# A change to a kernel

A Trainium2 kernel in raw Bass. Each change is traced through the code before it is run; then its result is given, and at the end why.

## The inputs

The reference program's inputs, by name, type and shape:

~~~text
x: float32 [3125, 64]
src: int32 [53125]
dst: int32 [53125]
edge_attr_32: float32 [53125, 32]
edge_type_3: int32 [53125]
edge_weight: float32 [53125]
L0_gnn_eps: float32 [3]
L0_gnn_W1: float32 [3, 64, 64]
L0_gnn_b1: float32 [3, 64]
L0_gnn_g1: float32 [3, 64]
L0_gnn_be1: float32 [3, 64]
L0_gnn_W2: float32 [3, 64, 64]
L0_gnn_b2: float32 [3, 64]
L0_gnn_g2: float32 [3, 64]
L0_gnn_be2: float32 [3, 64]
L0_gnn_bn_g: float32 [3, 64]
L0_gnn_bn_be: float32 [3, 64]
L1_gnn_W1: float32 [96, 128]
L1_gnn_b1: float32 [128]
L1_gnn_W2: float32 [128, 64]
L1_gnn_b2: float32 [64]
L1_gnn_W3: float32 [128, 128]
L1_gnn_b3: float32 [128]
L1_gnn_W4: float32 [128, 64]
L1_gnn_b4: float32 [64]
L2_gnn_Wl: float32 [64, 64]
L2_gnn_bl: float32 [64]
L2_gnn_Wa: float32 [32, 1]
L2_gnn_ba: float32 [1]
L2_gnn_Wd: float32 [64, 64]
L2_gnn_bd: float32 [64]
L2_gnn_Wf: float32 [192, 1]
L2_gnn_bf: float32 [1]
L3_gnn_weight: float32 [3, 64, 64]
L3_gnn_gamma: float32 [64]
L3_gnn_beta: float32 [64]
~~~

## The kernel

This version passes the check below. Parts that the changes do not touch are left out, as marked.

~~~python
import math
from contextlib import ExitStack, contextmanager
import concourse.bass as bass
from concourse import mybir
from concourse.alu_op_type import AluOpType as ALU
F32 = mybir.dt.float32
I32 = mybir.dt.int32
BF16 = mybir.dt.bfloat16
F16 = mybir.dt.float16
U16 = mybir.dt.uint16
ACT = mybir.ActivationFunctionType
AX = mybir.AxisListType.X
N = 3125
C = 64
E_EDGES = 53125
FE = 32
HID = 128
HEADS, HD = 4, 16
RELS = 3
TILE = 128
WIN = 32
NP_, NT = 125, 25
# ... lines 23 to 26 left out
BODY = 2 * HALF
T_GIVEN = -(-E_EDGES // (TILE * BODY)) * BODY
BLOCKS = -(-N // WIN)
T_SORTED = -(-(T_GIVEN + BLOCKS) // BODY) * BODY
CH = 4
NCH = -(-NT // CH)
ROW2 = C + 2 * HEADS + 2
FAR = 1 << 20
BIG = 1.0e30
# ... lines 36 to 42 stand in the diff
SLOTS = 128
SB = NT + 1
BLOCK_ROWS = SLOTS * SB
# ... lines 46 to 51 stand in the diff
P_B1, P_G1, P_BE1, P_B2, P_G2, P_BE2, P_BNG, P_BNB, P_EPS = range(0, 27, 3)
P_L1B3, P_BL, P_BD, P_GAMMA, P_BETA, P_BA, P_BF = range(27, 34)
P_WF, P_A1, P_A2, P_COLS = 34, 37, 41, 45
def cols(c):
    return slice(c * CH * NP_, min((c + 1) * CH, NT) * NP_)
def tiles(c):
    return range(c * CH, min((c + 1) * CH, NT))
class Chain:
    def __init__(self, eng, sem):
        self.eng, self.sem, self.n, self.i = eng, sem, 0, None
    def __call__(self, ins):
        ins.then_inc(self.sem, 1)
        self.n += 1
        if self.i is None:
            self.eng.wait_ge(self.sem, self.n)
        else:
            self.eng.wait_ge(self.sem, self.i * self.per + self.n)
    @contextmanager
    def loop(self, rounds, per):
        before = self.n
        with self.eng.Fori(0, rounds) as i:
            self.i, self.per = i, per
            yield i
            assert self.n == before + per, (self.n - before, per)
        self.i, self.n = None, before + per * rounds
class Carver:
    def __init__(self, whole, at=0):
        self.whole, self.at = whole, at
# ... lines 80 to 102 left out
def build(nc, I, out):
# ... lines 104 to 107 left out
    ids_out = dram("ids_out", [NT, 3, SB * SLOTS], F16)
    e1_out = dram("e1_out", [NT, SLOTS, SB * HID])
    deg_out = dram("deg_out", [2, NT, NP_])
    hot_out = dram("hot_out", [NT, SLOTS, SB * 128], BF16)
# ... lines 112 to 122 left out
    with ExitStack() as ctx:
        def sb(name, shape, dt=F32):
            return ctx.enter_context(nc.sbuf_tensor(name, shape, dt))
# ... lines 126 to 133 stand in the diff
        ones = sb("ones", [128, 128])
        zeros = sb("zeros", [128, BANK], BF16)
        prm = sb("prm", [128, P_COLS])
# ... lines 137 to 164 left out
        wz = sb("wz", [128, 4 * HID])
# ... lines 166 to 168 left out
        flag_f = sb("flag_f", [1, 2])
        flag = sb("flag", [1, 1], I32)
# ... lines 171 to 175 left out
        slot_row = keep([128, T_GIVEN], I32)
        rec_at = keep.at
        rec_in = keep([128, T_GIVEN, REC])
        rest_at = keep.at
        rk = Carver(arena, rec_at + 2 * QUARTER * REC)
        src_r, dst_r, dst_n, dst_w = (rk([128, T_GIVEN], I32) for _ in range(4))
        tile_no = rk([128, T_GIVEN], I32)
# ... lines 183 to 190 stand in the diff
        sh = Carver(arena, rest_at)
        recd = [sh([128, SB * REC]) for _ in range(2)]
        idt = [sh([128, 3, SB]) for _ in range(2)]
        idrow = [sh([3 * SB, SLOTS], F16) for _ in range(2)]
# ... lines 195 to 198 left out
        adj = [sh([128, NT, SLOTS], BF16) for _ in range(2)]
# ... lines 200 to 207 left out
        adj_in = [ring([128, NT, SLOTS], BF16) for _ in range(NA)]
# ... lines 209 to 335 left out
        vt = agg[0:HEADS, :]
        diag = work
# ... lines 338 to 344 stand in the diff
        def sem(name):
            if name in sems:
                return sems[name]
            if name not in branch_sems:
                if len(branch_sems) == len(by_branch):
                    by_branch.append(ctx.enter_context(nc.semaphore(f"branch{len(by_branch)}")))
                branch_sems[name] = by_branch[len(branch_sems)]
            return branch_sems[name]
# ... lines 353 to 363 left out
        V, A, M = nc.vector, nc.scalar.activation, nc.tensor.matmul
# ... lines 365 to 368 left out
        def norm_row(k, l, n):
            return tabn[:, 0:1, (3 * k + l) * C:(3 * k + l + 1) * C].to_broadcast([NP_, n, C])
        def half_tiles(i, h):
            return bass.ds(i * BODY + h * HALF, HALF)
# ... lines 373 to 378 stand in the diff
            loads = [(prm[:, :], I["params"]), (xt[:, :], I["x_t"]),
                     (xn[:, :, :], I["x"].rearrange("(i p) c -> p i c", p=NP_)),
                     (wgin[:, 0:3, :], I["L0_gnn_W1"].rearrange("l a b -> a l b")),
                     (wgin[:, 3:6, :], I["L0_gnn_W2"].rearrange("l a b -> a l b")),
                     (w1a, I["L1_gnn_W1"][0:C, :]), (w1b[0:FE, :], I["L1_gnn_W1"][C:C + FE, :]),
                     (w1b[FE:FE + 1, :], I["b1_row"]),
                     (w2[:, :], I["L1_gnn_W2"]), (w3a[:, :], I["L1_gnn_W3"][0:C, :]),
                     (w3b[:, :], I["L1_gnn_W3"][C:2 * C, :]), (w4[:, :], I["L1_gnn_W4"]),
                     (wl[:, :], I["L2_gnn_Wl"]), (wd[:, :], I["L2_gnn_Wd"]),
                     (wrel[:, :, :], I["L3_gnn_weight"].rearrange("r a b -> a r b")),
                     (brow[:, :], I["brow"])]
            loads += [(wz[FE * k:FE * k + FE, HID * k:HID * k + HID], I["L1_gnn_W1"][C:C + FE, :]) for k in range(4)]
            assert len(loads) == N_LOADS
            for to, of in loads:
                sp.dma_start(to, of).then_inc(sem("params"), 16)
        def block_rows(d):
            return recs[d * BLOCK_ROWS:(d + 1) * BLOCK_ROWS, :].rearrange("(p j) f -> p (j f)", j=SB)
        def sp_quarter(sp, q):
            sp.dma_start(rec_in[:, q * QUARTER:(q + 1) * QUARTER, :],
# ... lines 398 to 405 stand in the diff
            g.iota(iota_i[:, :], pattern=[[1, 128]], base=0, channel_multiplier=0).then_inc(sem("consts"), 1)
            g.iota(pidx_i[:, 0:1], pattern=[[0, 1]], base=0, channel_multiplier=1).then_inc(sem("consts"), 1)
            g.iota(tile_no, pattern=[[1, T_GIVEN]], base=0, channel_multiplier=0).then_inc(sem("consts"), 1)
# ... lines 409 to 415 stand in the diff
            d = dst_tm[0:E.ch, 0:E.nc, :]
            near = work[0:E.ch, 0, 0:E.nc, :]
            V.scalar_tensor_tensor(out=near, in0=d, scalar=float(FAR), in1=d, op0=ALU.is_lt,
                                   op1=ALU.mult).then_inc(sem("dve"), 1)
            chain.n += 1
            chain(V.tensor_reduce(base_f[0:E.ch, 0:E.nc], d, AX, ALU.min))
            chain(V.tensor_reduce(span[0:E.ch, 0:E.nc], near, AX, ALU.max))
            chain(V.tensor_tensor(span[0:E.ch, 0:E.nc], span[0:E.ch, 0:E.nc], base_f[0:E.ch, 0:E.nc],
                                  ALU.subtract))
            chain(V.tensor_scalar(base_f[0:E.ch, 0:E.nc], base_f[0:E.ch, 0:E.nc], float(N - 1), None,
                                  ALU.min))
            V.tensor_reduce(span[0:E.ch, 7:8], span[0:E.ch, 0:E.nc], AX, ALU.max)\
                .then_inc(sem("dve"), 1)
            chain.n += 1
        def dve_start(dve, chain):
            dve.wait_ge(sem("consts"), N_CONSTS)
            V.tensor_copy(iota_f[:, :], iota_i[:, :]).then_inc(sem("dve"), 1)
# ... lines 433 to 442 stand in the diff
            V.tensor_scalar(lower16, iota_f[:, :], pidx_f[:, 0:1], None, ALU.is_gt)
            chain(V.tensor_scalar(trash, pidx_f[:, 0:1], float(NT * BLOCK_ROWS), None, ALU.add))
            dve_rank(dve, chain)
        def dve_folds(dve, chain):
            dve.wait_ge(sem("params"), 16 * N_LOADS)
# ... lines 448 to 456 left out
            chain(V.tensor_tensor(fpq[:, 1:2], prm[0:C, P_WF + 1:P_WF + 2], prm[0:C, P_WF + 2:P_WF + 3],
                                  ALU.subtract))
            for k, of in ((0, fold[:, 2:5, :].rearrange("p a b -> p (a b)")), (9, prm[0:C, P_BNB:P_BNB + 3])):
                n = of.shape[1]
                chain(V.tensor_tensor(tabn[0:C, 1, k * C:(k + n) * C].rearrange("p (a b) -> p a b", b=C),
                                      ident[0:C, 0:C].unsqueeze(1).to_broadcast([C, n, C]),
                                      of.unsqueeze(2).to_broadcast([C, n, C]), ALU.mult))
# ... lines 464 to 468 left out
        def dve_rank(dve, chain):
            dve.wait_ge(sem("rank_in"), 64)
            for to, of in ((src_blk, src_r), (dst_blk, dst_r)):
                V.tensor_scalar(to, of, -float(NP_ // 2), 1.0 / NP_, ALU.add, ALU.mult).then_inc(sem("dve"), 1)
                chain.n += 1
            for step in (MAGIC, -MAGIC):
                dve.wait_ge(sem("dve"), chain.n)
                for to in (src_blk, dst_blk):
                    V.tensor_scalar(to, to, step, None, ALU.add).then_inc(sem("dve"), 1)
                    chain.n += 1
            dve.wait_ge(sem("dve"), chain.n)
            V.tensor_copy(src_h, src_blk).then_inc(sem("dve"), 1)
# ... lines 481 to 495 stand in the diff
            chain(V.tensor_tensor(test, dst_r, dst_w, ALU.is_ge))
            chain(V.tensor_reduce(broken[:, 1:2], test, AX, ALU.max))
            chain(V.scalar_tensor_tensor(out=test, in0=dst_blk, scalar=16.6, in1=tile_no, op0=ALU.mult,
                                         op1=ALU.subtract))
# ... lines 500 to 547 stand in the diff
                sp.dma_start(to, of).then_inc(sem("edges_in"), 16)
        def dve_edges(dve, chain, E):
            ch = E.ch
            b = base_f[0:ch, 0:E.nc]
            chain(V.tensor_scalar(bank_from[0:ch, 0:NB - 1], iota_f[0:ch, 1:NB], float(STEP), None, ALU.mult))
# ... lines 553 to 555 left out
            chain(V.tensor_tensor(cmp, b.unsqueeze(2).to_broadcast([ch, E.nc, NB - 1]),
                                  bank_from[0:ch, 0:NB - 1].unsqueeze(1).to_broadcast([ch, E.nc, NB - 1]), ALU.is_ge))
            chain(V.tensor_reduce(off_f[0:ch, 0:E.nc], cmp, AX, ALU.add))
            chain(V.scalar_tensor_tensor(out=off_f[0:ch, 0:E.nc], in0=off_f[0:ch, 0:E.nc], scalar=float(WIN),
                                         in1=b, op0=ALU.mult, op1=ALU.add))
            for c in range(E.nc):
                V.tensor_scalar(diag[0:ch, 0, c, 0:ch], ident[0:ch, 0:ch], base_f[0:ch, c:c + 1], None,
                                ALU.mult)
                V.tensor_scalar(diag[0:ch, 1, c, 0:ch], ident[0:ch, 0:ch], off_f[0:ch, c:c + 1], None,
# ... lines 565 to 583 left out
        def pe_edges(pe, E):
            for c in range(E.nc):
                pe.wait_ge(sem("diag_ready"), c + 1)
                M(bank(c, E.ch), ones[0:E.ch, :], diag[0:E.ch, 0, c, 0:E.ch], start=True, stop=True)
                M(bank(c, E.ch, 256)[0:1, :], ones[0:E.ch, 0:1], diag[0:E.ch, 1, c, 0:E.ch],
                  start=True, stop=True, skip_group_check=True).then_inc(sem("base_out"), 1)
        def pool_gather(pool, E, s, table, width):
            with pool.Fori(0, E.rounds) as i:
                for h in range(2):
                    pool.wait_ge(sem(f"staged{h}"), E.staged(s, i))
                    pool.sem_inc(sem("gather_started"), 1)
                    for k in range(HALF):
                        nc.gpsimd.indirect_dma_start(
                            out=rows[:, h, k, 0:width], out_offset=None, in_=table,
                            in_offset=bass.IndirectOffsetOnAxis(ap=stage[:, h, k:k + 1], axis=0))\
# ... lines 599 to 625 left out
        def dve_norm(dve, chain, q, after=None, base=None):
            base = 2 * q if base is None else base
            for part, (a, b) in enumerate(PARTS):
                if after is not None:
                    dve.wait_ge(*after(part))
# ... lines 631 to 640 left out
                dve.wait_ge(sem("ln_sd"), base + part + 1)
# ... lines 642 to 672 left out
        def ln3_root(act, part):
            a, b = PARTS3[part]
            act.wait_ge(sem("ln_var"), LN3 + part + 1)
            A(stat[:, 2, a:b], stat[:, 1, a:b], ACT.Sqrt).then_inc(sem("ln_sd"), 1)
        def ln3_end(dve, chain, part):
            a, b = PARTS3[part]
            dve.wait_ge(sem("ln_sd"), LN3 + part + 1)
# ... lines 680 to 694 left out
        def act_norm(act, q, base=None):
            base = 2 * q if base is None else base
            for part, (a, b) in enumerate(PARTS):
                act.wait_ge(sem("ln_var"), base + part + 1)
# ... lines 699 to 710 left out
        def pool_gin(pool, E):
            pool.wait_ge(sem("consts"), N_CONSTS)
# ... lines 713 to 778 left out
        def act_gin(act, E):
            act.wait_ge(sem("consts"), N_CONSTS)
# ... lines 781 to 887 left out
        def pe_edge(pe, E):
# ... lines 889 to 912 left out
            with pe.Fori(0, E.rounds) as i:
                for h in range(2):
                    at = pe_windows(pe, i, h)
                    pe.wait_ge(sem(f"attr_in{h}"), i * 16 + 16)
                    def project(p):
                        pe.wait_ge(sem("px_added"), i * 4 + (2 * h + p + 1))
                        for k in range(4 * p, 4 * p + 4):
                            ins = M(bank(7, HID, (k % 4) * HID),
                                    attr[:, h, k * TILE:(k + 1) * TILE], w1b[:, :], start=True, stop=True,
                                    skip_group_check=True)
# ... lines 923 to 954 left out
        def dve_edge(dve, chain, E):
# ... lines 956 to 987 left out
            dve_norm(dve, chain, 1, lambda part: (sem("m_ev"), (4, NCH)[part]))
        def act_edge(act, E):
# ... lines 990 to 1004 left out
            with act.Fori(0, E.rounds) as i:
                for h in range(2):
                    for p in range(2):
                        act.wait_ge(sem("px_added"), i * 4 + (2 * h + p + 2))
                        four = work[:, h, 4 * p:4 * p + 4, :]
                        A(four, four, ACT.Relu).then_inc(sem("relued"), 1)
# ... lines 1011 to 1032 left out
        def pe_made_weights(pe):
# ... lines 1034 to 1037 left out
            M(bank(7, 1, 256)[0:C, :], brow[:, 0:C], ones[0:1, 0:1], start=True, stop=True,
              skip_group_check=True).then_inc(sem("weights_made"), 1)
# ... lines 1040 to 1050 left out
            M(bank(6, C, 2 * HID)[0:NP_, :], ones[0:1, 0:NP_], brow[:, C:2 * C], start=True, stop=True,
              skip_group_check=True).then_inc(sem("weights_made"), 1)
# ... lines 1053 to 1112 left out
        def sp_att_tables(sp, E):
# ... lines 1114 to 1118 left out
            sp.dma_start(va_tab[N:N + WIN, :], I["nought"][:, 0:2 * HEADS]).then_inc(sem("va_tail"), 16)
# ... lines 1120 to 1122 left out
        def act_signs(act, chain, E):
            with chain.loop(E.rounds, 2) as i:
                for h in range(2):
                    act.wait_ge(sem(f"l_ready{h}"), i + 1)
                    A(msk[:, h], onehot[:, half_tiles(i, h), :], ACT.Copy, bias=-BIG, scale=BIG)\
                        .then_inc(sem("mask"), 1)
# ... lines 1129 to 1169 left out
        def dve_signs(dve, chain, E):
# ... lines 1171 to 1180 left out
            with chain.loop(E.rounds, 2 * HALF + 2) as i:
                for h in range(2):
# ... lines 1183 to 1199 left out
                    dve.wait_ge(sem("mask"), i * 2 + (h + 1))
                    wide = [TILE, HALF // 2, HEADS, WIN]
                    for p, done in enumerate(("l_half", f"l_ready{h}")):
                        four = slice(4 * p, 4 * p + 4)
# ... lines 1204 to 1210 left out
                    V.tensor_reduce(mxg[:, h, :], ps[:, 4 * BANK:6 * BANK].rearrange("p (a b) -> p a b", b=TILE),
                                    AX, ALU.max).then_inc(sem("l_max"), 1)
# ... lines 1213 to 1282 left out
        def pool_va(pool, E):
# ... lines 1284 to 1286 left out
            for c in range(E.nc):
                nc.gpsimd.indirect_dma_start(
                    out=winv[0:E.ch, c, :], out_offset=None, in_=va_tab,
                    in_offset=bass.IndirectOffsetOnAxis(ap=base_i[0:E.ch, c:c + 1], axis=0))\
# ... lines 1291 to 1505 left out
        def dve_rel(dve, chain, E):
# ... lines 1507 to 1538 left out
            dve_norm(dve, chain, 3, lambda part: (sem("y_ev"), (4, NCH)[part]))
# ... lines 1540 to 1551 left out
        def sp_out(sp, base=6):
            for part, (a, b) in enumerate(PARTS):
                sp.wait_ge(sem("xn_ready"), base + part + 1)
# ... lines 1555 to 1570 left out
        at_blk, first, held, before, full = (rest[:, 840 + k:841 + k] for k in range(5))
# ... lines 1572 to 1634 left out
        def act_sort(act):
            act.wait_ge(sem("consts"), N_CONSTS)
# ... lines 1637 to 1655 left out
                act.wait_ge(sem("attr_stored"), i * 16 + 16)
                A(attr_s, ps[0:FE, BANK:3 * BANK], ACT.Copy).then_inc(sem("attr_back"), 1)
            act.wait_ge(sem("attr_back"), T_SORTED // HALF + 1)
# ... lines 1659 to 1666 stand in the diff
                sp.dma_start(to, I[of]).then_inc(sem("edges_in"), 16)
            sp.wait_ge(sem("empty_ready"), 1)
# ... lines 1669 to 1671 left out
            with sp.Fori(0, T_GIVEN // HALF) as i:
                sp.wait_ge(sem("rec_free"), i + 1)
                sp.dma_start(rec[:, :, 4:RECORD], I["attr_r"][bass.ds(i * (HALF * TILE), HALF * TILE), :]
                             .rearrange("(k p) f -> p k f", p=TILE)).then_inc(sem("rec_attr"), 16)
            sp.wait_ge(sem("rec_free"), T_GIVEN // HALF + 1)
# ... lines 1677 to 1688 left out
        def pool_sort(pool):
            g = nc.gpsimd
            pool.wait_ge(sem("fb_start"), 1)
            g.memset(src_i[:, T_GIVEN:TM + BODY], 0).then_inc(sem("fb_consts"), 1)
            g.memset(rel_i[:, T_GIVEN:TM + BODY], 0).then_inc(sem("fb_consts"), 1)
            g.memset(rows[:, :, :, C:C + 1], 1.0).then_inc(sem("fb_consts"), 1)
            pool.wait_ge(sem("emptied"), 16 * (T_SORTED // HALF + 1))
            with pool.Fori(0, T_GIVEN // HALF) as i:
# ... lines 1697 to 1699 left out
                for k in range(HALF):
                    nc.gpsimd.indirect_dma_start(
                        out=records, out_offset=bass.IndirectOffsetOnAxis(ap=place_st[:, k:k + 1], axis=0),
                        in_=rec[:, k, :], in_offset=None).then_inc(sem("scattered_rec"), 16)
                pool.wait_ge(sem("scattered_rec"), i * (16 * HALF) + 16 * HALF)
                pool.sem_inc(sem("rec_free"), 1)
        def fits(eng):
            eng.wait_ge(sem("flag"), 1)
# ... lines 1708 to 1724 left out
        def act_passes(act, E):
# ... lines 1726 to 1728 left out
            act_signs(act, Chain(act, sem("act")), E)
# ... lines 1730 to 1750 left out
        def last_tile(d):
            return min((83 * d + 103) // 5, T_GIVEN - 1)
        def last_chunk(d):
            return last_tile(d) // CHUNK
        def groups(d):
# ... lines 1756 to 1772 stand in the diff
        DEGREES = 36
        STEPS = 26 * 2 + NT + 6
# ... lines 1775 to 1780 left out
        def tail_at(l, g, part):
            for i in range(NCH):
                c = NCH - 1 - i if l == 2 else i
                p = NT - 1 - tiles(c)[0] if l == 2 else tiles(c)[-1]
                if at_step(l, p) + (1 if l == 0 else 2) + part == g:
# ... lines 1786 to 1792 stand in the diff
            sp.wait_ge(sem("weights_made"), 7)
            for to, of in ((w3_rows[C:C + 1, :], b23[:, :]), (watt[C + 1:C + 2, :], batt[:, :]),
                           (xt_rows[C + 1:C + 2, :], ones[0:NT, 0:NP_]), (w1a_rows[C + 1:C + 2, :], I["b1_row"])):
                sp.dma_start(to, of).then_inc(sem("rows_in"), 16)
            ahead = 0
# ... lines 1798 to 1805 stand in the diff
                    sp.dma_start(recd[d % 2], block_rows(d)).then_inc(sem(f"block_in{d % 2}"), 16)
                    filed = (last_chunk(d) + 1) * CHUNK * REC
                    while ahead < NA and ahead + 2 <= d and (ahead + 1) * NT * SLOTS // 2 <= filed:
# ... lines 1809 to 1811 left out
                if step >= 1:
# ... lines 1813 to 1820 left out
                    sp.dma_start(ids_out[d].rearrange("k (j e) -> (k j) e", e=SLOTS), idrow[d % 2])\
# ... lines 1822 to 1854 left out
        def dve_shadow(dve, chain):
# ... lines 1856 to 1862 left out
            for step in range(STEPS):
# ... lines 1864 to 1885 left out
                if 1 <= step <= NT:
# ... lines 1887 to 1890 left out
                    ends = idrow[d % 2][0:SB, :]
# ... lines 1892 to 1912 left out
        def pe_shadow(pe):
            for c in range(NCH):
                pe_y(pe, -1, c, c)
            for step in range(STEPS):
                if step < NT:
# ... lines 1918 to 1929 left out
                    for g in range(7):
# ... lines 1931 to 1934 left out
                        for k, j in enumerate(sb_tiles(g)):
                            to = bank(4 + n % 2, SLOTS, k * SLOTS)
                            ins = M(to, hot_s[d % 2][:, j, :], hot_d[d % 2][:, j, :], start=True, stop=j != d,
                                    skip_group_check=True)
                            if j == d:
                                ins = M(to, hot_s[d % 2][:, NT, :], hot_d[d % 2][:, NT, :], start=False, stop=True,
                                        skip_group_check=True)
# ... lines 1942 to 1992 left out
        def act_shadow(act):
# ... lines 1994 to 1996 left out
            for step in range(STEPS):
                if step < NT:
# ... lines 1999 to 2008 left out
                    A(idrow[d % 2], bank(0, SLOTS)[0:3 * SB, :], ACT.Copy).then_inc(sem("ids_turned"), 1)
# ... lines 2010 to 2100 left out
        def pe_y(pe, l, i, c):
            if l < 0:
                if c == 0:
                    pe.wait_ge(sem("params"), 16 * N_LOADS)
# ... lines 2105 to 2129 left out
        def dve_low(dve, l, i, c):
            n = (l + 1) * NCH + i
            dve.wait_ge(sem("y_mid"), n + 1)
            V.tensor_tensor(y_parts(l, c)[:, :, 2 * C:3 * C], y_rest[:, 0:chunk(c), :], y_parts(l, c)[:, :, C:2 * C],
                            ALU.subtract).then_inc(sem("y_low"), 1)
# ... lines 2135 to 2202 left out
        def pe_degrees(pe):
            pe.wait_ge(sem("deg_made"), 1)
            nc.tensor.transpose(bank(5, NP_)[0:2 * NT, :], deg[:, 2:4, :].rearrange("p k i -> p (k i)"),
                                ident[0:NP_, 0:NP_]).then_inc(sem("deg_turned"), 1)
# ... lines 2207 to 2256 left out
        def pe_edge2(pe):
# ... lines 2258 to 2273 left out
            for step in range(E_STEPS):
                if step < G7:
# ... lines 2276 to 2280 left out
                    for k, j in enumerate(groups(d)[g]):
                        for piece in range(PIECES):
                            ins = M(bank(step % 4, HID, k * HID), src_hot[d % 2][0:NP_, j * SLOTS:(j + 1) * SLOTS],
                                    px[:, block_of(d, j), piece, :], start=piece == 0, stop=piece == 2,
                                    skip_group_check=True)
# ... lines 2286 to 2335 left out
        def dve_split(dve, bank_of, high, mid, low, left):
            for c in range(NCH):
                at = slice(c * CH, c * CH + chunk(c))
                dve.wait_ge(sem("tab_high"), c + 1)
                V.tensor_tensor(left(c), bank_of(c), high(at), ALU.subtract).then_inc(sem("tab_left"), 1)
                dve.wait_ge(sem("tab_mid"), c + 1)
                V.tensor_tensor(low(at), left(c), mid(at), ALU.subtract).then_inc(sem("tab_low"), 1)
# ... lines 2343 to 2473 left out
        def tables_att(dve, d):
# ... lines 2475 to 2479 left out
            V.tensor_scalar(hot_st[d % HS], row_s, pidx_f[:, 0:1], None, ALU.is_equal).then_inc(sem("rows_hot"), 1)
# ... lines 2481 to 2507 left out
        def pe_attention(pe):
            pe.wait_ge(sem("tab_low"), NCH + NCH)
            def gather(d, q):
# ... lines 2511 to 2515 left out
                for k, j in enumerate(sevens(d)[q]):
                    for piece in range(PIECES):
                        ins = M(bank(h_bank(n), UW, k * UW), hot_st[d % HS][0:NP_, j * SLOTS:(j + 1) * SLOTS],
                                p3[:, block_of(d, j), piece, 0:UW], start=piece == 0, stop=piece == 2,
                                skip_group_check=True)
                ins.then_inc(sem("h_got"), 1)
            def scatter(d, q):
# ... lines 2523 to 2530 left out
                for k, j in enumerate(halves(d)[q]):
                    ins = M(bank(6 + d % 2, NP_)[0:ROW, :], xmsg[n % 3][:, k, :],
                            hot32[(7 * d + j // 4) % NH][:, j % 4, 0:NP_], start=j == 0, stop=j == NT,
                            skip_group_check=True)
                ins.then_inc(sem("x_summed"), 1)
            for step in range(NT + 4):
                m = step - 3
                if 1 <= step <= NT:
# ... lines 2539 to 2543 left out
                    nc.tensor.transpose(bank(2, SLOTS)[0:NK, :], su_d[d % 2].rearrange("p k j -> p (k j)"),
                                        ident[:, :]).then_inc(sem("su_turned"), 1)
# ... lines 2546 to 2559 left out
                if 2 <= step <= NT + 1:
# ... lines 2561 to 2566 left out
                    for j in range(SB):
                        ins = M(bank(3, 12, 12 * j), hot_n[d % HN][:, j, :], picked[:, :, j], start=True, stop=True,
                                skip_group_check=True)
# ... lines 2570 to 2582 left out
                if 2 <= step <= NT + 1:
                    d = step - 2
                    pe.wait_ge(sem("peak_made"), d + 1)
                    for j in range(SB):
                        ins = M(bank(3, 12, 12 * j), hot_dt[d % HD_][0:NP_, j * SLOTS:(j + 1) * SLOTS],
                                hi(peak3[d % 2].rearrange("p t k -> p (t k)")), start=True, stop=True,
                                skip_group_check=True)
# ... lines 2590 to 2669 left out
        def dve_attention(dve, chain):
# ... lines 2671 to 2688 left out
            for step in range(NT + 5):
# ... lines 2690 to 2726 left out
                if 2 <= step <= NT + 1:
# ... lines 2728 to 2741 left out
                    V.tensor_tensor(third, second, hi(second), ALU.subtract).then_inc(sem("peak_made"), 1)
# ... lines 2743 to 2763 left out
                if 1 <= step <= NT:
# ... lines 2765 to 2768 left out
                    V.tensor_tensor(third, second, hi(second), ALU.subtract).then_inc(sem("sel_made"), 1)
# ... lines 2770 to 2772 left out
                if 2 <= step <= NT + 1:
# ... lines 2774 to 2778 left out
                    V.tensor_tensor(over, alpha[d % 4], over, ALU.subtract).then_inc(sem("over_made"), 1)
# ... lines 2780 to 2812 left out
        def pe_rel2(pe):
            for step in range(NCH + 1):
                if step < NCH:
                    c = step
                    part = sum(tiles(c)[-1] >= b for a, b in PARTS3)
                    pe.wait_ge(sem("xn_ready"), LN3 + part + 1)
# ... lines 2819 to 2904 left out
        def dve_rel2(dve, chain):
# ... lines 2906 to 2956 left out
            for step in range(G4 + LAG + 2):
                bn_step(step)
                if step < G4:
# ... lines 2960 to 2968 left out
                    V.tensor_tensor(
                        xrel[q % 3][:, 0, 0:m, :], bank(q % 4, m * C).rearrange("p (j f) -> p j f", f=C),
                        w_all[:, d, HALF * g:HALF * g + m].unsqueeze(2).to_broadcast([128, m, C]),
                        ALU.mult).then_inc(sem("r_made"), 1)
                d, at = divmod(step - LAG - 1, 4)
                if at == 0 and 1 <= d <= NT:
                    d -= 1
                    dve.wait_ge(sem("r_summed"), 4 * d + 4)
                    V.tensor_reduce(swh, bank(4 + d % 2, 3 * C)[0:NP_, :].rearrange("p (t f) -> p f t", t=3), AX,
# ... lines 2978 to 2983 left out
        def sp_fast(sp):
            sp_shadow(sp)
            sp_edge2(sp)
            sp_attention(sp)
# ... lines 2988 to 2994 stand in the diff
            act_made_weights(act)
            act_shadow(act)
            act_edge2(act)
# ... lines 2998 to 3004 stand in the diff
                            wgin[:, 3:6, :].rearrange("p a b -> p (a b)"), tabn[0:C, 0, 0:3 * C], ALU.mult)\
                .then_inc(sem("w2_scaled"), 1)
            dve_shadow(dve, chain)
            dve_edge2(dve, chain)
# ... lines 3009 to 3015 stand in the diff
            pe_edge2(pe)
            pe_attention(pe)
# ... lines 3018 to 3025 left out
                sp_sort(sp)
                sp_passes(sp, ordered)
# ... lines 3028 to 3033 stand in the diff
                pool_sort(pool)
                pool_passes(pool, ordered)
# ... lines 3036 to 3043 left out
        def _(dve):
            nonlocal dve_regs
            dve_regs = [dve.alloc_register(f"base{k}") for k in range(HALF)]
            chain = Chain(dve, sem("dve"))
# ... lines 3048 to 3065 left out
def lay_out(inputs):
# ... lines 3067 to 3072 left out
    for at, name in ((P_B1, "L0_gnn_b1"), (P_G1, "L0_gnn_g1"), (P_BE1, "L0_gnn_be1"), (P_B2, "L0_gnn_b2"),
                     (P_G2, "L0_gnn_g2"), (P_BE2, "L0_gnn_be2"), (P_BNG, "L0_gnn_bn_g"),
                     (P_BNB, "L0_gnn_bn_be")):
# ... lines 3076 to 3078 left out
    for at, name in ((P_BL, "L2_gnn_bl"), (P_BD, "L2_gnn_bd"),
                     (P_GAMMA, "L3_gnn_gamma"), (P_BETA, "L3_gnn_beta")):
# ... lines 3081 to 3086 left out
    flat = np.pad(a["dst"], (0, pad + TILE), constant_values=FAR).astype(np.int32)
# ... lines 3088 to 3122 left out
~~~

## The check

Each version is built for the chip and then run in the instruction-level simulator with its race detector on. The run must end, and the outputs must be finite and agree with the reference within bounds. A version can fail by a data race, a semaphore race, a deadlock, NaN or inf, wrong values, a read of memory that it has not written, or a refusal by the build. The simulator fills memory that was never written with NaN and refuses most reads of bytes that still belong to an earlier tile.

## Change 1, to the kernel above

~~~diff
--- before.py
+++ after.py
@@ -36,7 +36,7 @@
 NEG_SLOPE = 0.01
 BN_C = 1.0 / (1.0 + 1e-05) ** 0.5
 N_LOADS = 20
-N_CONSTS = 9
+N_CONSTS = 11
 ARENA = 35200
 NA = 9
 NH = 8
@@ -46,6 +46,7 @@
 REC = 4 + FE
 QUARTER = T_GIVEN // 4
 CHUNK = 8
+RANKED = (QUARTER, T_GIVEN - QUARTER)
 MAGIC = 12582912.0
 PIECES = 3
 YP = PIECES * C + 4
@@ -126,8 +127,8 @@
         TM = T_SORTED
         ident = sb("ident", [128, 128])
         iota_f = sb("iota_f", [128, 128])
-        pidx_i = sb("pidx_i", [128, 4], I32)
-        pidx_f = sb("pidx_f", [128, 4])
+        pidx_i = sb("pidx_i", [128, 5], I32)
+        pidx_f = sb("pidx_f", [128, 5])
         jmask = sb("jmask", [128, WIN])
         kmask = sb("kmask", [128, HEADS])
         m4 = sb("m4", [128, 4])
@@ -183,8 +184,10 @@
         src_blk, dst_blk, test, rank_f = (rk([128, T_GIVEN]) for _ in range(4))
         rank_i, high_i = (rk([128, T_GIVEN], I32) for _ in range(2))
         src_h, dst_h = (rk([128, T_GIVEN], F16) for _ in range(2))
-        oh_src, oh_dst = (rk([128, NT, T_GIVEN], F16) for _ in range(2))
-        run = rk([128, NT * T_GIVEN + 4], F16)
+        oh_part = [rk([128, NT, n], F16) for n in RANKED]
+        run_part = [rk([128, NT * n + 4], F16) for n in RANKED]
+        oh_dst = rk([128, NT, T_GIVEN], F16)
+        carry, sel4 = rk([128, NT], F16), rk([128, NT])
         lower16, ones16 = rk([128, 128], F16), rk([128, 128], F16)
         broken, trash, limit = rk([128, 4]), rk([128, 1]), rk([NT, NT])
         padding = rk([128, SB * REC])
@@ -338,7 +341,7 @@
         pe_regs = dve_regs = None
         def bank(b, n=BANK, off=0):
             return ps[:, b * BANK + off:b * BANK + off + n]
-        START = ("rank_in", "padded", "params", "consts", "pool", "dve", "ranked", "counted", "flag")
+        START = ("rank_in", "padded", "params", "consts", "dve", "ranked", "counted", "flag", "filed0", "filed1")
         sems = {name: ctx.enter_context(nc.semaphore(name)) for name in START}
         by_branch = []
         branch_sems = {}
@@ -373,6 +376,7 @@
         def sp_start(sp):
             for to, of in ((src_r, "src_e"), (dst_r, "dst_e"), (dst_n, "dst_next"), (dst_w, "dst_far")):
                 sp.dma_start(to, I[of]).then_inc(sem("rank_in"), 16)
+            sp.dma_start(rec_in[:, 0:QUARTER, :], I["rec_e"][:, 0:QUARTER, :]).then_inc(sem("padded"), 16)
             sp.wait_ge(sem("consts"), 2)
             for d in range(NT):
                 sp.dma_start(block_rows(d), padding).then_inc(sem("padded"), 16)
@@ -398,8 +402,8 @@
                          I["rec_e"][:, q * QUARTER:(q + 1) * QUARTER, :]).then_inc(sem(f"rec_in{q}"), 16)
         def pool_start(pool):
             g = nc.gpsimd
-            chain = Chain(pool, sem("pool"))
-            chain(g.memset(padding, 0.0))
+            g.memset(padding, 0.0).then_inc(sem("consts"), 1)
+            pool.wait_ge(sem("consts"), 1)
             g.memset(padding.bitcast(I32).rearrange("p (j f) -> p j f", f=REC)[:, :, 0:2], FAR)\
                 .then_inc(sem("consts"), 1)
             g.memset(wz[:, :], 0.0).then_inc(sem("consts"), 1)
@@ -409,7 +413,8 @@
             g.memset(ones[:, :], 1.0).then_inc(sem("consts"), 1)
             g.memset(ones16, 1.0).then_inc(sem("consts"), 1)
             g.memset(zeros[:, :], 0.0).then_inc(sem("consts"), 1)
-            chain(g.memset(ident[:, :], 0.0))
+            g.memset(ident[:, :], 0.0).then_inc(sem("consts"), 1)
+            pool.wait_ge(sem("consts"), N_CONSTS - 1)
             g.affine_select(out=ident[:, :], in_=ident[:, :], compare_op=ALU.not_equal, fill=1.0,
                             base=0, pattern=[[-1, 128]], channel_multiplier=1).then_inc(sem("consts"), 1)
         def dve_min_max(dve, chain, E):
@@ -433,10 +438,12 @@
             V.tensor_scalar(pidx_i[:, 1:2], pidx_i[:, 0:1], 31, None, ALU.bitwise_and).then_inc(sem("dve"), 1)
             V.tensor_scalar(pidx_i[:, 2:3], pidx_i[:, 0:1], 5, None, ALU.logical_shift_right)\
                 .then_inc(sem("dve"), 1)
-            chain.n += 3
+            V.tensor_scalar(pidx_i[:, 4:5], pidx_i[:, 0:1], 2, None, ALU.logical_shift_right)\
+                .then_inc(sem("dve"), 1)
+            chain.n += 4
             chain(V.tensor_scalar(pidx_i[:, 3:4], pidx_i[:, 0:1], 3, None, ALU.bitwise_and))
             chain(V.tensor_copy(pidx_f[:, :], pidx_i[:, :]))
-            for mask, n, c in ((jmask, WIN, 1), (kmask, HEADS, 2), (m4, 4, 3)):
+            for mask, n, c in ((jmask, WIN, 1), (kmask, HEADS, 2), (m4, 4, 3), (sel4, NT, 4)):
                 V.tensor_scalar(mask[:, :], iota_f[:, 0:n], pidx_f[:, c:c + 1], None, ALU.is_equal)
             V.tensor_copy(iota16[:, :], iota_f[:, :])
             V.memset(one16[:, :], 1.0)
@@ -481,15 +488,25 @@
             chain.n += 1
             chain(V.tensor_scalar(dst_h, dst_blk, 100.0, None, ALU.min))
             for k in range(NT):
-                ins = V.tensor_scalar(oh_src[:, k, :], src_h, float(k), None, ALU.is_equal)
-            V.memset(run[:, 0:1], 0.0)
+                ins = V.tensor_scalar(oh_part[0][:, k, :], src_h[:, 0:QUARTER], float(k), None, ALU.is_equal)
+            for part in range(2):
+                V.memset(run_part[part][:, 0:1], 0.0)
             chain(ins)
+            dve_scan(0).then_inc(sem("ranked"), 1)
+            for k in range(NT):
+                V.tensor_scalar(oh_part[1][:, k, :], src_h[:, QUARTER:T_GIVEN], float(k), None, ALU.is_equal)
             for k in range(NT):
                 ins = V.tensor_scalar(oh_dst[:, k, :], dst_h, float(k), None, ALU.is_equal)
             ins.then_inc(sem("ranked"), 1)
-            flat = oh_src.rearrange("p k t -> p (k t)")
-            V.tensor_tensor_scan(run[:, 1:1 + NT * T_GIVEN], flat, flat, 0.0, ALU.add, ALU.bypass)\
-                .then_inc(sem("ranked"), 1)
+            dve.wait_ge(sem("ranked"), 2)
+            dve_places(dve, chain, 0)
+            dve.wait_ge(sem("ranked"), 3)
+            chain(dve_scan(1))
+            ends = run_part[0][:, 0:NT * QUARTER].rearrange("p (k t) -> p k t", t=QUARTER)
+            begins = run_part[1][:, 0:NT * RANKED[1]].rearrange("p (k t) -> p k t", t=RANKED[1])
+            V.tensor_tensor(carry[:, 0:NT - 1], ends[:, 1:NT, 0], begins[:, 0:NT - 1, 0], ALU.subtract)
+            V.tensor_tensor(carry[:, NT - 1:NT], run_part[0][:, NT * QUARTER:NT * QUARTER + 1],
+                            begins[:, NT - 1, 0:1], ALU.subtract).then_inc(sem("ranked"), 1)
             chain(V.memset(broken, 0.0))
             chain(V.tensor_tensor(test, dst_r, dst_n, ALU.is_gt))
             chain(V.tensor_reduce(broken[:, 0:1], test, AX, ALU.max))
@@ -500,48 +517,86 @@
             chain(V.tensor_reduce(broken[:, 2:3], test, AX, ALU.min))
             chain(V.tensor_scalar(broken[:, 2:3], broken[:, 2:3], -20.7, None, ALU.is_lt))
             chain(V.tensor_scalar(limit, ident[0:NT, 0:NT], float(SLOTS), float(SLOTS), ALU.mult, ALU.add))
-            dve.wait_ge(sem("counted"), 1)
-            chain(V.tensor_tensor(test[0:NT, 0:NT], bank(0, NT)[0:NT, :], limit, ALU.is_gt))
+            dve.wait_ge(sem("counted"), 2)
+            four = test[0:4 * NT, 0:4 * NT].rearrange("p (k j) -> p k j", j=4)
+            V.tensor_scalar(four[:, :, 0], bank(0, NT)[0:4 * NT, :], m4[0:4 * NT, 0:1], None, ALU.mult)
+            chain(V.tensor_tensor(four[:, :, 1:4],
+                                  bank(7, 3 * NT, 256)[0:4 * NT, :].rearrange("p (k j) -> p k j", j=3),
+                                  m4[0:4 * NT, 1:4].unsqueeze(1).to_broadcast([4 * NT, NT, 3]), ALU.mult))
+            V.tensor_reduce(test[0:4 * NT, 128:128 + NT], four, AX, ALU.add).then_inc(sem("ranked"), 1)
+            dve.wait_ge(sem("counted"), 3)
+            chain(V.tensor_tensor(test[0:NT, 0:NT], bank(0, NT, 128)[0:NT, :], limit, ALU.is_gt))
             V.tensor_reduce(broken[0:NT, 3:4], test[0:NT, 0:NT], AX, ALU.max).then_inc(sem("ranked"), 1)
-            dve.wait_ge(sem("counted"), 2)
-            chain(V.tensor_reduce(flag_f[:, 0:1], bank(7, 4)[0:1, :], AX, ALU.add))
+            dve.wait_ge(sem("counted"), 4)
+            chain(V.tensor_reduce(flag_f[:, 0:1], bank(7, 4, 128)[0:1, :], AX, ALU.add))
             V.tensor_scalar(flag[:, :], flag_f[:, 0:1], 0.5, None, ALU.is_lt).then_inc(sem("flag"), 1)
-        def dve_places(dve, chain):
+        def dve_scan(part):
+            flat = oh_part[part].rearrange("p k t -> p (k t)")
+            return V.tensor_tensor_scan(run_part[part][:, 1:1 + NT * RANKED[part]], flat, flat, 0.0, ALU.add,
+                                        ALU.bypass)
+        def rank_bank(part, k):
+            n = RANKED[part]
+            return bank(1 + k // 4, n, k % 4 * n) if part == 0 else bank(1 + k % 6, n)
+        def dve_places(dve, chain, part):
+            at = slice(0, QUARTER) if part == 0 else slice(QUARTER, T_GIVEN)
             for k in range(NT):
-                dve.wait_ge(sem("rank_mm"), k + 1)
-                V.copy_predicated(rank_f, oh_src[:, k, :].bitcast(U16), bank(1 + k % 6, T_GIVEN))\
-                    .then_inc(sem("rank_taken"), 1)
-                dve.wait_ge(sem("rank_taken"), k + 1)
-            chain(V.tensor_copy(rank_i, rank_f))
-            chain(V.tensor_scalar(high_i, rank_i, 7, None, ALU.logical_shift_right))
-            chain(V.tensor_scalar(high_i, high_i, 1, None, ALU.bitwise_and))
-            chain(V.tensor_scalar(rank_i, rank_i, SLOTS - 1, None, ALU.bitwise_and))
-            chain(V.tensor_tensor(test, src_blk, dst_blk, ALU.is_equal))
-            chain(V.tensor_tensor(test, test, high_i, ALU.mult))
-            chain(V.tensor_scalar(rank_f, src_blk, -1.0, float(NT), ALU.mult, ALU.add))
-            chain(V.tensor_tensor(rank_f, rank_f, test, ALU.mult))
-            chain(V.tensor_tensor(rank_f, rank_f, src_blk, ALU.add))
-            chain(V.scalar_tensor_tensor(out=rank_f, in0=dst_blk, scalar=float(BLOCK_ROWS), in1=rank_f, op0=ALU.mult,
-                                         op1=ALU.add))
-            chain(V.scalar_tensor_tensor(out=rank_f, in0=rank_i, scalar=float(SB), in1=rank_f, op0=ALU.mult,
-                                         op1=ALU.add))
-            V.tensor_scalar(slot_row, rank_f, trash, None, ALU.min).then_inc(sem("places_made"), 1)
+                if part == 0:
+                    if k == 0:
+                        dve.wait_ge(sem("counted"), 1)
+                    chain(V.copy_predicated(rank_f[:, at], oh_part[0][:, k, :].bitcast(U16), rank_bank(0, k)))
+                else:
+                    dve.wait_ge(sem("rank_mm"), k + 1)
+                    V.copy_predicated(rank_f[:, at], oh_part[1][:, k, :].bitcast(U16), rank_bank(1, k))\
+                        .then_inc(sem("rank_taken"), 1)
+                    dve.wait_ge(sem("rank_taken"), k + 1)
+            chain(V.tensor_copy(rank_i[:, at], rank_f[:, at]))
+            chain(V.tensor_scalar(high_i[:, at], rank_i[:, at], 7, None, ALU.logical_shift_right))
+            chain(V.tensor_scalar(high_i[:, at], high_i[:, at], 1, None, ALU.bitwise_and))
+            chain(V.tensor_scalar(rank_i[:, at], rank_i[:, at], SLOTS - 1, None, ALU.bitwise_and))
+            chain(V.tensor_tensor(test[:, at], src_blk[:, at], dst_blk[:, at], ALU.is_equal))
+            chain(V.tensor_tensor(test[:, at], test[:, at], high_i[:, at], ALU.mult))
+            chain(V.tensor_scalar(rank_f[:, at], src_blk[:, at], -1.0, float(NT), ALU.mult, ALU.add))
+            chain(V.tensor_tensor(rank_f[:, at], rank_f[:, at], test[:, at], ALU.mult))
+            chain(V.tensor_tensor(rank_f[:, at], rank_f[:, at], src_blk[:, at], ALU.add))
+            chain(V.scalar_tensor_tensor(out=rank_f[:, at], in0=dst_blk[:, at], scalar=float(BLOCK_ROWS),
+                                         in1=rank_f[:, at], op0=ALU.mult, op1=ALU.add))
+            chain(V.scalar_tensor_tensor(out=rank_f[:, at], in0=rank_i[:, at], scalar=float(SB), in1=rank_f[:, at],
+                                         op0=ALU.mult, op1=ALU.add))
+            V.tensor_scalar(slot_row[:, at], rank_f[:, at], trash, None, ALU.min)\
+                .then_inc(sem("places_made" if part else "ranked"), 1)
         def pe_start(pe):
             pe.wait_ge(sem("consts"), N_CONSTS)
             pe.wait_ge(sem("ranked"), 1)
-            for t in range(T_GIVEN):
-                ins = M(bank(0, NT)[0:NT, :], oh_src[:, :, t], oh_dst[:, :, t], start=t == 0, stop=t == T_GIVEN - 1)
+            pe_rank(pe, 0)
+            pe.wait_ge(sem("ranked"), 2)
+            by_quarter = oh_dst.rearrange("p k (j u) -> p (k j) u", u=QUARTER)
+            rest_src = oh_part[1].rearrange("p k (j u) -> p (k j) u", u=QUARTER)
+            for u in range(QUARTER):
+                M(bank(0, NT)[0:4 * NT, :], by_quarter[:, :, u], oh_part[0][:, :, u], start=u == 0,
+                  stop=u == QUARTER - 1, skip_group_check=True)
+                ins = M(bank(7, 3 * NT, 256)[0:4 * NT, :], by_quarter[:, :, u], rest_src[:, :, u], start=u == 0,
+                        stop=u == QUARTER - 1, skip_group_check=True)
             ins.then_inc(sem("counted"), 1)
-            pe.wait_ge(sem("ranked"), 3)
-            M(bank(7, 4)[0:1, :], ones[:, 0:1], broken, start=True, stop=True).then_inc(sem("counted"), 1)
-        def pe_places(pe):
-            pe.wait_ge(sem("ranked"), 2)
+            pe.wait_ge(sem("ranked"), 5)
+            M(bank(0, NT, 128)[0:NT, :], sel4[0:4 * NT, :], test[0:4 * NT, 128:128 + NT], start=True, stop=True)\
+                .then_inc(sem("counted"), 1)
+            pe.wait_ge(sem("ranked"), 6)
+            M(bank(7, 4, 128)[0:1, :], ones[:, 0:1], broken, start=True, stop=True).then_inc(sem("counted"), 1)
+        def pe_rank(pe, part):
+            n = RANKED[part]
             for k in range(NT):
-                if k >= 6:
+                if part and k >= 6:
                     pe.wait_ge(sem("rank_taken"), k - 5)
-                M(bank(1 + k % 6, T_GIVEN), lower16, oh_src[:, k, :], start=True, stop=False)
-                M(bank(1 + k % 6, T_GIVEN), ones16, run[:, k * T_GIVEN:(k + 1) * T_GIVEN], start=False, stop=True)\
-                    .then_inc(sem("rank_mm"), 1)
+                M(rank_bank(part, k), lower16, oh_part[part][:, k, :], start=True, stop=False, skip_group_check=True)
+                if part:
+                    M(rank_bank(part, k), ones16, carry[:, k:k + 1].to_broadcast([128, n]), start=False, stop=False,
+                      skip_group_check=True)
+                ins = M(rank_bank(part, k), ones16, run_part[part][:, k * n:(k + 1) * n], start=False, stop=True,
+                        skip_group_check=True)
+                if part:
+                    ins.then_inc(sem("rank_mm"), 1)
+            if part == 0:
+                ins.then_inc(sem("counted"), 1)
         def sp_edges(sp, E):
             for to, of in ((src_i[:, 0:E.t], E.src), (dst_i[:, 0:E.t], E.dst), (rel_i[:, 0:E.t], E.rel),
                            (wgt[:, 0:E.t], E.wgt)):
@@ -1659,8 +1714,10 @@
             act.wait_ge(sem("attr_stored"), 16 * (T_SORTED // HALF + 1))
             act.sem_inc(sem("dst_back"), 1)
         def sp_sort(sp):
-            sp.wait_ge(sem("counted"), 2)
-            sp.wait_ge(sem("padded"), 16 * NT)
+            sp.wait_ge(sem("counted"), 4)
+            sp.wait_ge(sem("padded"), 16 * NT + 16)
+            for k in range(2):
+                sp.wait_ge(sem(f"filed{k}"), 16 * CHUNK * len(range(k, QUARTER // CHUNK, 2)))
             sp.sem_inc(sem("fb_start"), 1)
             for to, of in ((src_i[:, 0:T_GIVEN], "src_e"), (dst_i[:, 0:T_GIVEN], "dst_e"),
                            (rel_i[:, 0:T_GIVEN], "rel_e"), (wgt[:, 0:T_GIVEN], "wgt_e")):
@@ -1756,17 +1813,21 @@
             return [range(4 * g, min(4 * g + 4, SB)) for g in range(7)]
         def sb_tiles(g):
             return range(4 * g, min(4 * g + 4, NT))
-        def pool_records(pool):
-            pool.wait_ge(sem("places_made"), 1)
-            pool.wait_ge(sem("padded"), 16 * NT)
-            for c in range(T_GIVEN // CHUNK):
-                pool.wait_ge(sem(f"rec_in{((c + 1) * CHUNK - 1) // QUARTER}"), 16)
-                if c >= 4:
-                    pool.wait_ge(sem(f"filed{c % 4}"), 16 * CHUNK * (c // 4))
+        def pool_records(pool, part):
+            if part == 0:
+                pool.wait_ge(sem("ranked"), 3)
+                pool.wait_ge(sem("padded"), 16 * NT + 16)
+            else:
+                pool.wait_ge(sem("places_made"), 1)
+            for c in (range(QUARTER // CHUNK), range(QUARTER // CHUNK, T_GIVEN // CHUNK))[part]:
+                if part:
+                    pool.wait_ge(sem(f"rec_in{((c + 1) * CHUNK - 1) // QUARTER}"), 16)
+                if c >= 2:
+                    pool.wait_ge(sem(f"filed{c % 2}"), 16 * CHUNK * (c // 2))
                 for t in range(c * CHUNK, (c + 1) * CHUNK):
                     nc.gpsimd.indirect_dma_start(
                         out=recs, out_offset=bass.IndirectOffsetOnAxis(ap=slot_row[:, t:t + 1], axis=0),
-                        in_=rec_in[:, t, :], in_offset=None).then_inc(sem(f"filed{c % 4}"), 16)
+                        in_=rec_in[:, t, :], in_offset=None).then_inc(sem(f"filed{c % 2}"), 16)
         OPEN = 4
         READY = 5 * CH
         LAST_E1 = 40
@@ -1786,7 +1847,7 @@
                     return i, c
             return None, None
         def sp_shadow(sp):
-            for q in range(4):
+            for q in range(1, 4):
                 if q == 2:
                     sp.wait_ge(sem("places_made"), 1)
                 sp_quarter(sp, q)
@@ -1798,8 +1859,8 @@
             for step in range(NT + 1):
                 if step < NT:
                     d = step
-                    for c in range(max(0, last_chunk(d) - 3), last_chunk(d) + 1):
-                        sp.wait_ge(sem(f"filed{c % 4}"), 16 * CHUNK * (c // 4 + 1))
+                    for c in range(max(0, last_chunk(d) - 1), last_chunk(d) + 1):
+                        sp.wait_ge(sem(f"filed{c % 2}"), 16 * CHUNK * (c // 2 + 1))
                     if d >= 2:
                         sp.wait_ge(sem("ids_made"), d - 1)
                         sp.wait_ge(sem("attr_packed"), d - 1)
@@ -2988,7 +3049,7 @@
             sp_rel2(sp)
             sp_out(sp, LN4)
         def pool_fast(pool):
-            pool_records(pool)
+            pool_records(pool, 1)
             pool_edge2(pool)
             pool_rel2(pool)
         def act_fast(act):
@@ -2998,7 +3059,7 @@
             act_attention(act)
             act_rel2(act)
         def dve_fast(dve, chain):
-            dve_places(dve, chain)
+            dve_places(dve, chain, 1)
             dve_folds(dve, chain)
             dve.wait_ge(sem("weights_made"), 7)
             V.tensor_tensor(wgin[:, 3:6, :].rearrange("p a b -> p (a b)"),
@@ -3009,7 +3070,8 @@
             dve_attention(dve, chain)
             dve_rel2(dve, chain)
         def pe_fast(pe):
-            pe_places(pe)
+            pe.wait_ge(sem("ranked"), 4)
+            pe_rank(pe, 1)
             pe_made_weights(pe)
             pe.wait_ge(sem("w2_scaled"), 1)
             pe_shadow(pe)
@@ -3028,6 +3090,7 @@
         @block.gpsimd
         def _(pool):
             pool_start(pool)
+            pool_records(pool, 0)
             with pool.If(fits(pool)), branch(fast_sems):
                 pool_fast(pool)
             with pool.Else(), branch(sorted_sems):
~~~

### Trace

1. Hunks in order.
- `N_CONSTS` 9 to 11; `RANKED`; `pidx_i`/`pidx_f` gain column 4.
- `oh_src`/`run` split into `oh_part`/`run_part`; new `carry`, `sel4`.
- `START` drops "pool", adds "filed0", "filed1".
- `sp_start` loads quarter 0 of `rec_in` on "padded".
- `pool_start` counts on "consts".
- `dve_start` writes `pidx_i[:, 4:5]` and `sel4`.
- `dve_rank` has two scans, part-0 places, `carry`, and a masked count in banks 0 and 7.
- `dve_places`, `pe_start` and `pe_rank` work by part, with banks from `rank_bank`.
- `sp_sort` waits on "counted" 4, "padded" +16 and "filed".
- `pool_records` is split; two filed semaphores replace four.
- `sp_shadow`, the fast functions and the Pool block follow.

2. Sizes. `HALF` is 8 if `four` covers half of it, so BODY = 16 and T_GIVEN = 26 * 16 = 416. QUARTER = 104 and RANKED = (104, 312). There are 52 chunks of 8, of which 13 lie in part 0.

3. Does the "consts" count agree? Increments: padding 1, FAR 2, wz 3, three iotas 4 to 6, ones 7, ones16 8, zeros 9, ident 10, affine_select 11. `wait_ge(sem("consts"), N_CONSTS - 1)` is 10, so ident is filled before the select. SP's wait for 2 now means both padding memsets are done. All increments come from one engine. Closed.

4. `dve_start`: four increments (iota copy, `1:2`, `2:3`, `4:5`) match `chain.n += 4`. `sel4[p, k]` is 1 where p >> 2 == k. PE reads it after "ranked" 5, which a later DVE instruction raises, on a strict FIFO engine. Closed.

5. Space. In 4-byte words, old one-hots and run were 5200 + 5200 + 5202. New: 1300 + 3900, 1302 + 3902, 5200, carry 13, sel4 25. Growth is about 40 words. The carver's start comes from `keep` lines left out, so no total can be formed; the growth is small.

6. "ranked" by hand, all by DVE: scan 0 gives 1; last `oh_dst` gives 2; `slot_row` of part 0 gives 3; `carry` gives 4; masked reduce gives 5; `broken[0:NT, 3:4]` gives 6. "counted" by PE: part-0 ranks 1, count matmuls 2, `sel4` product 3, broken sum 4. DVE needs counted 1, which needs ranked 1 only. DVE needs counted 2, which needs ranked 2. Counted 3 needs ranked 5 and counted 4 needs ranked 6. There is no cycle and each semaphore has one incrementing engine.

7. Is the rank arithmetic right? Part 0 gives cum0 before k plus the local rank. Part 1 gives `carry` + run1 = (cum0 through k - cum1 before k) + (cum1 before k + local) = cum0 through k + local. That continues part 0 inside block k. For k = 24 the end is column 25 * 104 = 2600, handled by its own line; `run_part[0]` has 2604 columns. Per-partition values stay within 416, exact in fp16. Closed.

8. Is the block count right? `by_quarter[:, :, u]` is 100 columns at step 104, row p = 4k + j. Bank 0 gets [100, 25], valid for j = 0. Bank 7 at 256 gets [100, 75], valid where its j + 1 equals p & 3. `m4` masks both, the reduce over 4 gives [100, 25] in `test[:, 128:153]`, and `sel4` sums the four rows of each k. The first masked write has no increment, but the chained one after it completes later on the FIFO engine. Right values.

9. PSUM groups. `rank_bank(0, k)` is bank 1 + k // 4 at (k % 4) * 104. k = 0: bank 1, 0..103. k = 13: bank 4, 104..207. k = 24: bank 7, 0..103. Each pair opens and closes before the next `start=True`, which clears bits, not data. The interleaved count groups use different banks, 0 and 7. Accumulation is sound.

10. Does anything keep the engines apart on a bank during part 0? DVE passes `dve.wait_ge(sem("ranked"), 2)` and waits for counted 1. It then runs 25 times
`chain(V.copy_predicated(rank_f[:, at], oh_part[0][:, k, :].bitcast(U16), rank_bank(0, k)))`.
Trips 0 to 23 read banks 1 to 6, and trip 24 reads bank 7, columns 0..103, all 128 partitions.
PE, after raising counted 1, executes `pe.wait_ge(sem("ranked"), 2)`. DVE raised that before its own reads began, so it does not hold PE behind them. PE then issues 104 pairs, the second of each being
`M(bank(7, 3 * NT, 256)[0:4 * NT, :], by_quarter[:, :, u], rest_src[:, :, u], ...)`.
This writes bank 7, columns 256..330, on partitions 0..99, hence in all four quadrants.

11. Is there a later edge between them? DVE's trip 24 follows counted 1, not counted 2. Completion of trip 24 is signalled only on "dve" by the chain, and then on ranked 3, which PE does not await before the counts. PE's next wait is ranked 5, after all of them. So the read of bank 7 and the 104 writes of bank 7 are unordered. The bytes are disjoint, but the Trainium skill's PSUM page states that a TensorE write and a VectorE read on the same bank and quadrant at once raise a collision even at disjoint columns, and that guarding must be by bank and quadrant.

12. Do they meet in time? The 24 chained copies take a few microseconds. The 208 matmuls, of 25 and 75 columns and at cold clock, take several more, and both start from about counted 1. Trip 24 falls plausibly inside PE's stream. In the earlier layout rank banks were 1 to 6, with 0 and 7 kept for counts, so no such pair existed.

13. Other bank pairs. Banks 1 to 6 of part 0 are next written by `pe_rank(pe, 1)` after ranked 4, past ranked 3. Bank 0 at 128 is written after ranked 5, when DVE has read bank 0. Bank 7 at 128 is written after ranked 6. Part 1 recycles six banks through "rank_taken" k - 5. All closed.

14. "filed" waits. Chunk c waits 128 * (c // 2), so chunk c - 2 has landed. Part 0 gives filed0 7 chunks and filed1 6; `len(range(k, 13, 2))` gives 7 and 6. At c = 13 the record wait is 111 // 104 = 1, and at c = 51 it is 3; quarter 0 rides on "padded" (25 * 16 + 16), which part 0 awaits. `sp_shadow` waits for the last two chunks, one per semaphore. Closed.

15. Arena reuse: `rk` starts after quarters 0 and 1 of `rec_in`, so the early load and `sp_quarter(1)` miss the rank buffers. Quarters 2 and 3 wait for places_made. Apart from Pool's wait for "fb_start", the other engines' sorted-branch gating is left out.

16. Ranking: counts, arithmetic and waits hold. The one fault is the unordered bank 7 pair of steps 10 and 11, met before the flag on every run. The forecast is a PSUM bank conflict between the DVE read of `rank_bank(0, 24)` and PE's count matmuls. The remaining doubt is whether the detector judges by bank or only by bytes.

Verdict before the run: it fails with a data race (chance of passing: 24 in 100).

### Result

The version failed with a data race.

~~~text
RaceCondition: Single-core race (core 0)
WRITE(wz) without proper synchronization with prior op WRITE(wz) which is Pool instruction #7, but this WRITE is only synchronized with Pool instructions through #6. The current op is SDMA packets on HWDGE queue of SP (qSPDynamicHW) engines 0,1,2,3,4,5,6,7,8,9,10,11,12,13,14,15 (#46 on engine 0).
Prior Instruction I-1539 :  PL Memset out=[dt.float32@wz_set:[[512, 128], [1, 512]]] mode=Const constant=0  update:S[consts]++1
Current Instruction I-99 :  SP DMACopy out=[dt.float32@wz_set:[[512, 32], [1, 128]]] in=[dt.float32@in_L1_gnn_W1_set+8192:[[128, 32], [1, 128]]] queue=qSPDynamicHW mode=Copy oob_is_err=True cce_op=AluOpType.bypass single_packet=False ant_dge_precooked=True  update:S[params]+=16
~~~

## Trying a fix

The message says that an SP DMA of `L1_gnn_W1` into `wz`, I-99, is not ordered after the Pool memset of `wz`, I-1539. That memset is Pool instruction #7, and SP's synchronization reaches only #6. Before the change the padding memset counted on "pool", so `sp.wait_ge(sem("consts"), 2)` covered the FAR memset (1) and `wz` (2). The new `g.memset(padding, 0.0).then_inc(sem("consts"), 1)` moves these to 2 and 3. SP now passes after FAR and reaches the four `wz` loads in `loads` too early. Step 3 lists `wz` as 3 but closes the point for padding alone. SP needs count 3. Raising its one wait restores both orders and leaves Pool's order and `N_CONSTS` alone. The other printed "consts" waits, 1, `N_CONSTS - 1` and `N_CONSTS`, fit their uses.

~~~diff
--- before.py
+++ after.py
@@ -378,5 +378,5 @@
                 sp.dma_start(to, I[of]).then_inc(sem("rank_in"), 16)
             sp.dma_start(rec_in[:, 0:QUARTER, :], I["rec_e"][:, 0:QUARTER, :]).then_inc(sem("padded"), 16)
-            sp.wait_ge(sem("consts"), 2)
+            sp.wait_ge(sem("consts"), 3)
             for d in range(NT):
                 sp.dma_start(block_rows(d), padding).then_inc(sem("padded"), 16)
~~~

Count 3 includes the `wz` memset, so the padding stores and all four `wz` loads follow their Pool writes. Pool raises this count without waiting for SP, so no cycle arises, and no total or address changes. The risk is a fault that the early stop hid: the bank 7 read and count matmuls of steps 10 and 11 stay unordered on the chip, although their bytes are disjoint. A detector that judges by bank would report them next. Chance of passing: 70 in 100.

The patched version failed with a data race.

~~~text
PsumBankConflict: PSUM bank conflict (core 0): DVE READ(ps) and the earlier PE WRITE(ps) both use PSUM bank 7, partitions 0-31, and nothing orders them: the earlier instruction is PE instruction #106 and engine DVE is only synchronized with PE instructions through #50. Two engines may not access one 2048-byte PSUM bank within the same 32-partition quadrant at the same time, reads included and whether or not their bytes overlap (here partitions 0-99 on PE and 0-127 on DVE): the bank is one single-ported RAM per partition and the hardware does not arbitrate. On trn2 the NEFF runs to completion and NRT reports TRAINIUM_NC_ERROR_TYPE_PSUM_COLLISION (NRT_EXEC_COMPLETED_WITH_ERR, code 1004), a colliding read can return corrupted data and a colliding Activation or DVE write is mostly dropped; measured for every pairing of a PE write, an Activation read or write and a DVE read or write in one block, clean across quadrants and across banks. Order the two with a semaphore wait, or put them on different banks. (neuron-cc's scheduler fences such pairs, in a pass concourse does not run; Tile seri
~~~

### A second try, on top of the first

The `wz` race is gone and a fault it hid now shows. The message, cut at its end, names a DVE read of bank 7 on partitions 0-127 beside PE write #106 on 0-99. DVE's synchronization reaches PE #50: the 25 pairs of `pe_rank(pe, 0)` end there, at "counted" 1. Then 56 count matmuls bring PE to #106, the bank 7 member of pair 28. The read is trip 24, `rank_bank(0, 24)`, columns 0 to 103, as steps 10 and 11 found; PE's wait for "ranked" 2 precedes that read. Banks 1 to 6 have 96 columns left, too few for 104, and a second interleaved group in bank 0 would clear written-bits. PE must wait for "ranked" 3, which follows every chained part-0 copy. Later bank 0 and 7 pairs are ordered by "counted" 2 to 4, "ranked" 5 and 6 and the flag.

~~~diff
--- before.py
+++ after.py
@@ -569,5 +569,5 @@
             pe.wait_ge(sem("ranked"), 1)
             pe_rank(pe, 0)
-            pe.wait_ge(sem("ranked"), 2)
+            pe.wait_ge(sem("ranked"), 3)
             by_quarter = oh_dst.rearrange("p k (j u) -> p (k j) u", u=QUARTER)
             rest_src = oh_part[1].rearrange("p k (j u) -> p (k j) u", u=QUARTER)
~~~

"ranked" 3 comes from the `slot_row` write, after the chained trip 24, so the bank 7 read ends before the count matmuls begin. DVE reaches it needing only "counted" 1, which PE has already raised, so no cycle arises. It also implies "ranked" 2, so `oh_dst` and `oh_part[1]` are ready. Counts and addresses stay the same. The remaining risk is another hidden fault in the later branch, whose code is partly left out. Chance of passing: 80 in 100.

The patched version passed the check.

The run confirms `wz` and bank 7 ordered; not run on a chip. Both faults are cured, with excess order: "ranked" 3 also holds the bank 0 counts and waits past trip 24 to `slot_row`, giving up that overlap. "restores both orders": padding's was never lost. "would clear written-bits": only with `start=True`, so "must wait" is not the sole cure. Citing the flag for PE guesses at left-out lines.

## Why change 1 failed

Rule for `wz`: a count on "consts" vouches only for the increments it includes and for what is ordered before them. Pool raises them in program order, and by the Trainium skill's DMA page a DMA's semaphore waits happen on the issuing sequencer before dispatch. The code shows no other edge. Before the change, Pool's wait on its own chain covered the padding memset.

Rule for bank 7: two engines on one bank and quadrant need an order even when their bytes are disjoint. The second run's message states it, as does the page named in step 11.

On a chip a late memset would erase loaded weights. Twenty-five padding DMAs and sixteen loads are issued before the first `wz` load, so a loss is possible but unlikely in time (not run).

The trace in hindsight. The forecast of a data race was right, but its cause was not the one that stopped the first run: it rested on bank 7 in steps 10 to 12. Step 3 recounted "wz 3" and "SP's wait for 2" correctly, then closed without asking what SP writes after that wait. Step 16 is false in "counts, arithmetic and waits hold" and in "The one fault".

Steps 10 and 11 hold: once `wz` was ordered, the next run reported that pair. It also settles the doubt in step 16, since the check judges by bank and quadrant. The overlap in step 12 is a timing guess, which the message did not need. Step 15 rested partly on left-out lines.

To carry over. When a change adds, removes or moves an increment on a counting semaphore, recount every partial wait on it and list all buffers touched after that wait, not only the final total. Finding one fault does not close the other steps.
